# A change to a kernel

A Trainium2 kernel in raw Bass. Each change is traced through the code before it is run; then its result is given, and at the end why.

## The inputs

From the reference program:

~~~python
kernel_name = 'mk_gnn_resnorm_d4_gnn_r8_8b0f88'
~~~

The reference program's inputs, by name, type and shape:

~~~text
x: float32 [12500, 32]
src: int32 [212500]
dst: int32 [212500]
edge_attr_3: float32 [212500, 3]
L0_gnn_W1: float32 [32, 64]
L0_gnn_b1: float32 [64]
L0_gnn_W2: float32 [64, 64]
L0_gnn_b2: float32 [64]
L0_gnn_W3: float32 [64, 64]
L0_gnn_b3: float32 [64]
L0_gnn_W4: float32 [64, 32]
L0_gnn_b4: float32 [32]
L2_gnn_W1: float32 [64, 32, 32]
L2_gnn_R1: float32 [32, 32]
L2_gnn_b1: float32 [32]
L2_gnn_g1: float32 [32]
L2_gnn_be1: float32 [32]
L2_gnn_W2: float32 [64, 32, 32]
L2_gnn_R2: float32 [32, 32]
L2_gnn_b2: float32 [32]
L2_gnn_g2: float32 [32]
L2_gnn_be2: float32 [32]
L2_gnn_W3: float32 [64, 32, 32]
L2_gnn_R3: float32 [32, 32]
L2_gnn_b3: float32 [32]
L2_gnn_g3: float32 [32]
L2_gnn_be3: float32 [32]
L3_gnn_w: float32 [4, 32, 32]
L3_gnn_fc_w: float32 [1, 64]
L3_gnn_fc_b: float32 [1]
L3_gnn_bias: float32 [32]
~~~

## The kernel

This version passes the check below. Parts that the changes do not touch are left out, as marked.

~~~python
from contextlib import ExitStack
import concourse.bass as bass
from concourse import mybir
F32 = mybir.dt.float32
BF16 = mybir.dt.bfloat16
F16 = mybir.dt.float16
I32 = mybir.dt.int32
ALU = mybir.AluOpType
ACT = mybir.ActivationFunctionType
AX = mybir.AxisListType
P = 128
N = 12500
C = 32
HID = 64
NT = -(-N // P)
# ... lines 16 to 18 left out
G = 16
# ... lines 20 to 22 left out
SUBS = G // SUB
ET = 1664
RING = 4
TURNS = ET // (RING * G)
HALVES = RING * TURNS
WIN = P
BT = 7
# ... lines 30 to 32 left out
BLOCKS = NT // BT
# ... lines 34 to 39 left out
NEAR_TURNS = {"gin1": 13, "gin2": 8, "gcn1": 13, "gcn2": 13}
# ... lines 41 to 51 left out
KS = 4
K12 = KS * KS
BASIS = KS + K12
# ... lines 55 to 58 left out
WHOLE = (2, 5, 8, 11, BLOCKS)
# ... lines 60 to 64 left out
assert ET * P >= E and NT % BT == 0 and BLOCKS % 2 == 0 and ET % P == 0 and HALVES * G == ET
# ... lines 66 to 73 left out
    def __init__(self, sem, plan, lead=0, wide=None):
        self.sem, self.lead = sem, lead
# ... lines 76 to 87 left out
    def done(self, phase, k):
        return k + (self.bases[self.WAY[0]][phase] + self.lead + 1)
def build(nc, x, src_tile, dst_tile, dst_base, half_base, src_row, dst_ext, attr_tile, gW1, gb1, gW2, gb2, gW3, gb3,
          gW4, gb4, sW, sR, sb_, sg, sbe, aw, fc_w, fc_b, abias, out):
    ctx = ExitStack()
    with ctx:
        def sb(name, shape, dt=F32):
            return ctx.enter_context(nc.sbuf_tensor(name, shape, dt))
        def sem(name):
            return ctx.enter_context(nc.semaphore(name))
# ... lines 98 to 100 left out
        basis_d = nc.dram_tensor("basis_d", [P, ET * BASIS], F32).ap()
# ... lines 102 to 104 left out
        TABLE = {"gin1": x, "gin2": tab_h, "gcn1": tabs["gcn1"], "gcn2": tabs["gcn2"], "sp1": tabs["sp1"],
                 "sp2": tabs["sp2"], "sp3": tabs["sp3"], "collect": tab_att}
        ROW = {p: C for p in TABLE}
        ROW["gin2"], ROW["collect"] = HID, L3ROW
        PASSES = ["gin1", "gin2", "gcn1", "gcn2", "sp1", "sp2", "sp3", "collect", "apply"]
        SPLINE = ["sp1", "sp2", "sp3"]
# ... lines 111 to 125 left out
        firsts_of = sb("firsts_of", [33, ET], I32)
# ... lines 127 to 130 left out
        src_i = xc_flat[:, 2 * DT:3 * DT].bitcast(I32)
        low = xc_flat[:, 0:NT * HID // 2].bitcast(BF16).rearrange("p (t c) -> p t c", c=HID)
        staged_counts = nodes[:, 0:GROUP].bitcast(BF16).rearrange("p (s n) -> p s n", s=2)
        code_i = nodes[:, 0:CODES].bitcast(I32)
# ... lines 135 to 154 left out
        free_at = ET + HALVES
        self_row, own_row, dst_f = (xc_flat[:, free_at + j * MOST:free_at + (j + 1) * MOST] for j in range(3))
        assert free_at + 3 * MOST <= NT * C
        work = sb("work", [P, 11144])
# ... lines 159 to 164 left out
        bs = carve(2 * G * BASIS).rearrange("p (h t k) -> p h t k", h=2, k=BASIS)
# ... lines 166 to 211 left out
        half_prev = sb("half_prev", [1, HALVES + 1], I32)
        far = sb("far", [P, 1])
        far_i = sb("far_i", [1, 1], I32)
        seams = sb("seams", [P, len(STARTS) - 1])
        seam_i = sb("seam_i", [P, len(STARTS) - 1], I32)
        attr = sb("attr", [P, 2, G, 3])
        hat = sb("hat", [P, G, 3, KS])
        bas = sb("bas", [P, 2, G, BASIS])
# ... lines 220 to 222 left out
        iota_i = sb("iota_i", [P, GW], I32)
# ... lines 224 to 245 left out
        rw = sb("rw", [P, 3, P])
# ... lines 247 to 249 left out
        wh = sb("wh", [P, C])
        fcb = sb("fcb", [P, 1])
        v8r = sb("v8r", [P, SCAL])
        warm = sb("warm", [P, 1])
# ... lines 254 to 259 stand in the diff
        penr = sb("penr", [SCAL, P])
        carry = sb("carry", [SCAL, P + 1])
        init = sb("init", [P, SCAL])
        ps = ctx.enter_context(nc.psum_tensor("ps", [P, 8, 512], F32))
        oh_close = ps[:, 6, 0:2 * G * TW].rearrange("p (h t j) -> p h t j", h=2, j=TW)
# ... lines 265 to 267 left out
        halves, subs = HALVES, HALVES * SUBS
        AGGREGATES = [p for p in PASSES if p != "collect"]
        near_subs = {p: near_halves(p) * SUBS for p in LINEAR}
        every = {p: subs for p in AGGREGATES}
        made_u = {p: subs for p in SPLINE + ["apply"]}
        chunked = sum(SIZES) // G
        onehot_ready = Signal(sem("onehot_ready"), {**{p: near_halves(p) + 1 for p in LINEAR}, "apply": chunked},
                              wide={p: halves + (p in LINEAR) for p in AGGREGATES})
        sums_ready = Signal(sem("sums_ready"), {**near_subs, "apply": chunked * SUBS}, lead=RING * SUBS, wide=every)
        added = Signal(sem("added"), {p: SUB * near_subs[p] for p in LINEAR}, lead=2 * SUB,
                       wide={p: ET for p in AGGREGATES})
        u_ready = Signal(sem("u_ready"), {**made_u, "apply": chunked * SUBS}, lead=RING * SUBS, wide=made_u)
        ut_ps = Signal(sem("ut_ps"), {}, lead=2, wide={p: subs for p in SPLINE})
        ut_ready = Signal(sem("ut_ready"), {}, lead=2, wide={p: subs for p in SPLINE})
        z_ready = Signal(sem("z_ready"), {}, lead=4, wide={p: 2 * subs for p in SPLINE})
        y_ready = Signal(sem("y_ready"), {}, lead=4 * SUBS, wide={p: 2 * subs for p in SPLINE})
        msg_ready = Signal(sem("msg_ready"), {}, wide={p: 2 * subs for p in SPLINE})
        v_ready = Signal(sem("v_ready"), {p: ET for p in SPLINE}, lead=2 * G, wide={})
        mom_ps = Signal(sem("mom_ps"), {p: ET for p in SPLINE}, lead=8, wide={})
        mom_added = Signal(sem("mom_added"), {p: ET for p in SPLINE}, lead=8, wide={})
        mom_zero = Signal(sem("mom_zero"), {p: halves + RING for p in SPLINE}, wide={})
        agg_ps = Signal(sem("agg_ps"), {p: halves + 1 for p in SPLINE}, lead=2, wide={})
        agg_added = Signal(sem("agg_added"), {**{p: halves + 1 for p in SPLINE}, "apply": chunked}, lead=2, wide={})
# ... lines 291 to 305 left out
        basis_made = Signal(sem("basis_made"), {p: halves for p in SPLINE}, wide={})
        near_in = sem("near_in")
        near_made = sem("near_made")
        rows_turned_ps, rows_turned = sem("rows_turned_ps"), sem("rows_turned")
        tiles_turned_ps, tiles_turned = sem("tiles_turned_ps"), sem("tiles_turned")
# ... lines 311 to 316 stand in the diff
        rows_in = [sem("rows_in0"), sem("rows_in1")]
        rows_out = [sem(f"rows_out{r}") for r in range(RING)]
        attr_in = [sem("attr_in0"), sem("attr_in1")]
        bas_ready = Signal(sem("bas_ready"), {"gin1": halves}, lead=2)
        turn_chain = sem("turn_chain")
# ... lines 322 to 336 left out
        NODE = ["gin1", "gin2", "gcn1", "gcn2", "sp1", "sp2", "sp3", "apply"]
        HIDDEN = ["gin1", "gin2"]
        hid_ps = Signal(sem("hid_ps"), {p: BLOCKS for p in HIDDEN})
        hid_ready = Signal(sem("hid_ready"), {p: BLOCKS for p in HIDDEN}, lead=2)
        fm_ps = Signal(sem("fm_ps"), {"gin1": BLOCKS})
        out_ps = Signal(sem("out_ps"), {p: BLOCKS for p in NODE}, lead=2)
        out_done = Signal(sem("out_done"), {p: BLOCKS for p in NODE}, lead=4)
        fm_done = Signal(sem("fm_done"), {"gin1": BLOCKS}, lead=1)
        TURNED = ["x", "gin2", "gcn1", "sp1", "sp2", "sp3", "collect"]
        PROJ = ["sp1", "sp2", "sp3", "collect"]
        tstaged = Signal(sem("tstaged"), {p: BLOCKS for p in TURNED})
        turned_ps = Signal(sem("turned_ps"), {p: BLOCKS for p in TURNED}, lead=2)
        turned = Signal(sem("turned"), {p: BLOCKS for p in TURNED}, lead=2)
        proj_ps = Signal(sem("proj_ps"), {p: BLOCKS for p in PROJ}, lead=2)
        proj_done = Signal(sem("proj_done"), {p: BLOCKS for p in PROJ}, lead=2)
# ... lines 352 to 358 left out
        LEADS = {"pe": [sums_ready, ut_ps, z_ready, mom_ps, agg_ps, out_ps, turned_ps, proj_ps, cturn_ps],
                 "dve": [added, u_ready, y_ready, v_ready, mom_added, agg_added, bas_ready, out_done, proj_done,
# ... lines 361 to 379 left out
        def ring_uses(p, close, r):
            n = 0
            for q in PASSES[:PASSES.index(p)]:
                ring = ring_of(q, close)
                n += (near_halves(q) if close else halves) // ring if r < ring else 0
            return n
        def rows_landed(p, uses):
            return (SPLINE.index(p) * TURNS + uses) * (16 * SUB)
# ... lines 388 to 401 left out
        def near_plan(p):
            hpt = near_halves(p) // NEAR_TURNS[p]
            steps, left = [], [(j, s) for j in range(hpt) for s in range(SUBS)]
            for c in range(UPT * NCH):
                upto = (c + 1) * hpt * SUBS // (UPT * NCH)
                steps.append((divmod(c, NCH), [left.pop(0) for _ in range(upto - (hpt * SUBS - len(left)))]))
            return hpt, steps
        def hold(eng, name, s, value):
            eng.wait_ge(s, value)
            eng.sem_inc(held[name], 1)
        def rows(p, r):
            w = {"gin1": C + 4, "apply": L3ROW}.get(p) or ROW[p]
            return work[:, r * G * w:(r + 1) * G * w].rearrange("p (t c) -> p t c", c=w)
        def one_hot_rows(p):
            return oh if p in SPLINE or p == "apply" else oh_rows
        def acc_rows(p):
            return {"gin1": C + 1, "gin2": HID, "apply": P}.get(p, C)
        def flat(bank, n, rows_=P):
            return ps[0:rows_, bank:bank + -(-n // 512), :].rearrange("p b n -> p (b n)")[:, 0:n]
        STORES = ["gin2", "gcn1", "gcn2", "sp1", "sp2", "sp3", "collect"]
# ... lines 422 to 433 left out
        for l in range(3):
            for k0 in range(KS):
                LOADS.append((wk[k0 * C:(k0 + 1) * C, l, :, :], sW[l].rearrange("(k m) c o -> m c k o", m=KS)[k0]))
            for q in range(QT):
                LOADS.append((rw[q * C:(q + 1) * C, l, q * C:(q + 1) * C], sR[l]))
# ... lines 439 to 442 left out
        def _(sp):
            sp.dma_start(xn[:, :, :], x.rearrange("(t p) c -> p t c", p=P)).then_inc(xload, 16)
            for dst, src in ((target.bitcast(I32), dst_tile), (first_target.bitcast(I32), dst_base.broadcast_to([P, ET])),
                             (base[:, :], dst_base)):
                sp.dma_start(dst, src).then_inc(xload, 16)
            def store_table(p):
                n = STORES.index(p) + 1
                src = {"gin2": tb_h, "gcn1": tb, "gcn2": tb, "collect": tb_att}.get(p, xc[:, :, :])
# ... lines 451 to 454 left out
            def index_loads(p, close=True):
                near, ring = close and p in UNIT, ring_of(p, close)
                turns, hpt = (NEAR_TURNS[p], near_halves(p) // NEAR_TURNS[p]) if near else (TURNS, RING)
                first = DENSE[p] if near else 0
                if near and p == "gin1":
                    def load_idx(i, j):
                        r, use = j % ring, (hpt // ring) * i + j // ring
                        if not (isinstance(use, int) and use == 0):
                            sp.wait_ge(gathered[p][r], use * (16 * G))
                        sp.dma_start(idx[:, r, :],
                                     src_tile[:, bass.ds((hpt * i + j) * G + first, G)]).then_inc(idx_in[r], 16)
                    def turn_(i, ahead):
                        for o in range(STEPS):
                            if o < ahead:
                                load_idx(i, o + ring)
                    for h in range(2):
                        sp.dma_start(attr[:, h, :, :].rearrange("p t d -> p (t d)"),
                                     attr_tile[:, h * G * 3:(h + 1) * G * 3]).then_inc(attr_in[h], 16)
                    for j in range(ring):
                        load_idx(0, j)
                    with sp.Fori(0, turns - 1) as i:
# ... lines 476 to 504 stand in the diff
                                         edge_rows[:, bass.ds(tile0 * L3ROW, G * L3ROW)]).then_inc(rows_in[h], 16)
            sp.dma_start(src_i, src_tile[:, 0:DT]).then_inc(src_in, 16)
            def load_segments(q):
                n, e0 = SIZES[q], P * STARTS[q]
# ... lines 509 to 511 left out
                for dst, src in ((dst_row, dst_ext[1 + e0:1 + e0 + P * n]), (before_row, dst_ext[e0:e0 + P * n]),
                                 (after_row, dst_ext[2 + e0:2 + e0 + P * n]), (self_row, flat_src[e0:e0 + P * n])):
                    sp.dma_start(dst[:, 0:n].bitcast(I32), src.rearrange("(p e) -> p e", p=P)).then_inc(seg_in, 16)
            def load_rows(q, j):
                first, n, before = chunk_halves(q)
                k, m = first + j, before + j
                sp.wait_ge(u_ready.sem, u_ready.done("apply", SUBS * (m - 2) + SUBS - 1))
                sp.wait_ge(rows_out[k % RING], 16 * (k // RING + 1))
                sp.dma_start(weigh_in[:, m % 2, :, :].rearrange("p t c -> p (t c)"),
                             edge_rows[:, k * (G * L3ROW):(k + 1) * (G * L3ROW)]).then_inc(rows_in[m % 2], 16)
            def collect_in_chunks():
                sp.dma_start(xc_flat[:, 0:ET].bitcast(I32), dst_tile).then_inc(near_in, 16)
# ... lines 524 to 534 stand in the diff
                        if 0 <= late < n // 2:
                            load_rows(q, 2 * late)
                            load_rows(q, 2 * late + 1)
                        if late == n // 2:
                            load_segments(q + 1)
                q = len(STARTS) - 1
                for q_ in range(q):
                    first, n, _ = chunk_halves(q_)
                    late = max(0, HALVES - (first + n) - 8)
# ... lines 544 to 552 left out
            def rest(close):
# ... lines 554 to 558 left out
                for p in PASSES[1:-1]:
                    store_table(p)
                    if p == "sp1":
                        for h in range(2):
                            sp.wait_ge(bas_out[h], 16 * (HALVES // 2))
                    if p == "collect" and close:
                        collect_in_chunks()
                        continue
                    if p == "collect":
                        for dst, src in ((t1, dst_ext[1:1 + P * ET]), (pen_f, dst_ext[0:P * ET]),
                                         (pen_b, dst_ext[2:2 + P * ET])):
                            sp.dma_start(dst.bitcast(I32), src.rearrange("(p e) -> p e", p=P)).then_inc(seg_in, 16)
                        sp.dma_start(pen_self.bitcast(I32), src_row).then_inc(seg_in, 16)
                    index_loads(p, close)
                if not close:
                    sp.wait_ge(scal_copied.sem, scal_copied.done("collect", halves - 1))
                    for r in range(RING):
                        sp.wait_ge(rows_out[r], 16 * TURNS)
                    sp.wait_ge(table_ready, 2 * len(STORES) + 1)
                    index_loads("apply", close)
# ... lines 579 to 586 left out
        def _(pool):
            pool.memset(rw[:, :, :], 0.0).then_inc(rw_clear, 1)
# ... lines 589 to 594 left out
                               pattern=[[-1, P]], channel_multiplier=1).then_inc(consts, 1)
            pool.affine_select(out=real[:, :], in_=real[:, :], compare_op=ALU.is_ge, fill=0.0,
                               base=LAST_ROWS - 1, pattern=[[0, 1]], channel_multiplier=-1).then_inc(consts, 1)
            pool.iota(code_i, pattern=[[1, CODES]], base=0, channel_multiplier=0).then_inc(consts, 1)
# ... lines 599 to 604 stand in the diff
                        cols = slice(b * BN, (b + 1) * BN if b < BLOCKS - 1 else NP + WIN)
                        hold(pool, "pool", out_ps.sem, out_ps.done(before, b))
                        if p == "gin2":
                            pool.memset(acc[HID:P, cols], 0.0).then_inc(acc_clear, 1)
# ... lines 609 to 611 left out
                if p != "gin1":
                    hold(pool, "pool", stored, 32 * (STORES.index(p) + 1))
                else:
                    hold(pool, "pool", ones_set, 1)
# ... lines 616 to 621 stand in the diff
                            hold(pool, "pool", scal_copied.sem, scal_copied.done(p, k - RING))
# ... lines 623 to 633 stand in the diff
                    gathers(p, close)
            two_ways(pool, rest)
        @block.tensor
        def _(pe):
# ... lines 638 to 658 left out
            def kernels_product(p, k, s, half):
                u = 2 * (SUBS * k + s) + half
                hold(pe, "pe", ut_ready.sem, ut_ready.done(p, SUBS * k + s))
                pe.wait_ge(y_ready.sem, y_ready.done(p, u - 2))
                for q in range(2):
                    last = nc.tensor.matmul(ps[:, 2 + 2 * half + q, :], ut[:, s % 2, 2 * half + q, :],
                                            wk[:, SPLINE.index(p), :, :].rearrange("p k c -> p (k c)"),
# ... lines 666 to 670 left out
            def edge_pass(p):
                with pe.Fori(0, TURNS) as i:
                    for r in range(RING):
                        k, h = RING * i + r, r % 2
                        hold(pe, "pe", onehot_ready.sem, onehot_ready.done(p, k))
                        if p in SPLINE:
# ... lines 677 to 686 left out
                        elif p == "apply":
# ... lines 688 to 690 left out
                        else:
                            hold(pe, "pe", gathered[p][r], (i + 1) * (16 * G))
# ... lines 693 to 713 left out
            def piece_product(p, c, r, landed, sides):
                groups = UNIT[p] // OCT
                hold(pe, "pe", piece_in[r], landed * 16)
# ... lines 717 to 725 left out
            def near_gin1(p):
                hpt = near_halves(p) // NEAR_TURNS[p]
# ... lines 728 to 732 left out
                def turn_(i, first=False):
                    for o in range(STEPS):
                        for x, (j, s) in enumerate(gin1_subs(o)):
                            k, h, r = hpt * i + j, j % 2, j % 3
                            if s == 0:
                                hold(pe, "pe", onehot_ready.sem, onehot_ready.done(p, k))
                                hold(pe, "pe", gathered[p][r], ((hpt // 3) * i + (j // 3 + 1)) * (16 * G))
                            near_sums(p, k, h, s, lambda q: rows(p, r)[:, s * SUB + q, 0:acc_rows(p)])
                            for b in range(3 * x, min(3 * x + 3, OCT)):
                                build_counts(OCT * (STEPS * i + o) + b, b)
                            if piece_at(o, x, first) is not None:
                                dense(i, piece_at(o, x, first))
                pe.wait_ge(parts_ready, 1)
                turn_(0, first=True)
                with pe.Fori(1, NEAR_TURNS[p]) as i:
                    turn_(i)
            def near_pass(p):
                hpt, steps = near_plan(p)
                npr, n_in = PIECES[p], pieces_before(p)
                pe.wait_ge(parts_ready, list(UNIT).index(p) + 1)
                with pe.Fori(0, NEAR_TURNS[p]) as i:
                    for c, ((u, ch), subs_) in enumerate(steps):
# ... lines 755 to 759 left out
                        for j, s in subs_:
                            k, h, rr = hpt * i + j, j % 2, j % RING
                            if s == 0:
                                hold(pe, "pe", onehot_ready.sem, onehot_ready.done(p, k))
                                hold(pe, "pe", gathered[p][rr], ((hpt // RING) * i + (j // RING + 1)) * (16 * G))
                            near_sums(p, k, h, s, lambda q: rows(p, rr)[:, s * SUB + q, 0:acc_rows(p)])
            def moments(p):
                l = SPLINE.index(p)
# ... lines 768 to 776 left out
                with pe.Fori(0, TURNS) as i:
                    for r in range(RING):
                        k, kernel = RING * i + r, 0
                        for t in range(G):
# ... lines 781 to 783 left out
                            hold(pe, "pe", v_ready.sem, v_ready.done(p, n))
# ... lines 785 to 791 left out
                for kernel in range(K12):
                    times_kernel(HALVES, 0, kernel)
            def half_sums(p, q):
                first, n, before = chunk_halves(q)
                with pe.Fori(0, n // 2) as i:
# ... lines 797 to 808 left out
            def whole_blocks(q):
                _, n, before = chunk_halves(q)
                hold(pe, "pe", agg_added.sem, agg_added.done("apply", before + n - 1))
                for b in range(WHOLE[q - 1] if q else 0, WHOLE[q]):
                    hold(pe, "pe", out_done.sem, out_done.done("apply", b - 2))
# ... lines 814 to 818 left out
            def turn_rows(q):
                first, halves_, _ = chunk_halves(q)
                n, b = SIZES[q], SIZES[q] // P
                hold(pe, "pe", scal_copied.sem, scal_copied.done("collect", first + halves_ - 1))
# ... lines 823 to 844 left out
            def turn(name):
                proj = {"sp1": rw[:, 0, :], "sp2": rw[:, 1, :], "sp3": rw[:, 2, :], "collect": v8[:, :]}.get(name)
                with pe.Fori(0, BLOCKS // 2) as i:
# ... lines 848 to 861 left out
                    if proj is not None:
                        for h in range(2):
# ... lines 864 to 869 left out
                            last.then_inc(proj_ps.sem, 1)
# ... lines 871 to 877 left out
            def node_phase(p, close):
# ... lines 879 to 891 left out
                for b in range(BLOCKS):
# ... lines 893 to 899 left out
                    if p in HIDDEN and b + 1 < BLOCKS:
# ... lines 901 to 906 left out
                    for j in range(BT):
# ... lines 908 to 910 left out
                        elif p == "gin2":
                            last = nc.tensor.matmul(to(C), hid[0:HID, b % 2, j * P:(j + 1) * P], w4[:, :], start=True, stop=True)
                        elif p == "apply":
                            last = nc.tensor.matmul(to(C), tile(P, b, j), wh[:, :], start=True, stop=True)
                        elif close and p in UNIT:
# ... lines 916 to 923 left out
            def chunk_turns(name, n):
                with pe.Fori(0, n // 2) as i:
# ... lines 926 to 936 left out
            def rest(close):
# ... lines 938 to 948 left out
                for p in SPLINE:
# ... lines 950 to 954 left out
                turn("collect")
                if close:
                    for q in range(len(STARTS)):
# ... lines 958 to 960 left out
                        half_sums("apply", q)
                        whole_blocks(q)
                else:
# ... lines 964 to 966 left out
                    edge_pass("apply")
                    node_phase("apply", close)
            two_ways(pe, rest, [asked])
        @block.scalar
        def _(act):
# ... lines 972 to 982 left out
            def turn(name):
                with act.Fori(0, BLOCKS // 2) as i:
                    for h in range(2):
                        b = 2 * i + h
                        hold(act, "act", turned_ps.sem, turned_ps.done(name, b))
                        if name in PROJ:
                            hold(act, "act", proj_ps.sem, proj_ps.done(name, b - 2))
# ... lines 990 to 993 left out
            def hidden(p):
# ... lines 995 to 1002 left out
                for b in range(BLOCKS):
# ... lines 1004 to 1009 left out
                    if b + 1 < BLOCKS:
                        relu(b + 1)
            def store_basis():
                with act.Fori(0, HALVES // 2) as i:
                    for h in range(2):
                        k = 2 * i + h
                        act.wait_ge(bas_ready.sem, bas_ready.done("gin1", k))
                        act.dma_start(basis_d[:, bass.ds(k * (G * BASIS), G * BASIS)],
                                      bas[:, h, :, :].rearrange("p t k -> p (t k)")).then_inc(bas_out[h], 16)
            def store_counts():
# ... lines 1020 to 1027 left out
                def turn_(i, first=False, last=False):
                    for o in range(STEPS):
                        k, h = STEPS * i + o, o % 2
                        if first and o == FIRST_DENSE:
                            load_piece(0, 0)
                            load_piece(0, 1)
                        for b in range(OCT):
                            if b == SUB + 1:
                                act.wait_ge(bas_ready.sem, bas_ready.done("gin1", k))
                                act.dma_start(basis_d[:, bass.ds(k * (G * BASIS), G * BASIS)],
                                              bas[:, h, :, :].rearrange("p t k -> p (t k)")).then_inc(bas_out[h], 16)
                                if not (last and o >= STEPS - 2):
                                    act.dma_start(attr[:, h, :, :].rearrange("p t d -> p (t d)"),
                                                  attr_tile[:, bass.ds((k + 2) * (G * 3), G * 3)]).then_inc(attr_in[h], 16)
                            hold(act, "act", built.sem, built.done("gin1", OCT * k + b))
                            if b == 0:
                                hold(act, "act", counts_out[h], 16 * (STEPS // 2) * i + 16 * (o // 2 + 1))
                            out_ = staged_counts[:, h, :].rearrange("p (q m t w) -> p q m t w", q=3, t=OCT, w=LW)
                            nc.scalar.activation(out_[:, :, :, b, :],
                                                 ps[:, 3 * (b % 2):3 * (b % 2) + 3, 0:CODES // 3]
                                                 .rearrange("p q (m w) -> p q m w", w=LW), ACT.Copy).then_inc(evicted.sem, 1)
                            c = piece_at(o, b // SLOTS, first) if b % SLOTS == SLOTS - 1 or b == OCT - 1 else None
                            if c is not None and c + 2 < NCH:
                                load_piece(i, c + 2)
                            elif c is not None and not first and not last:
                                load_piece(i + 1, NCH - 1 - c)
                        act.wait_ge(evicted.sem, evicted.done("gin1", OCT * k + OCT - 1))
                        act.dma_start(counts_d[bass.ds(k, 1), :, :, :].rearrange("g c p n -> p (g c) n"),
                                      staged_counts[:, h, :].rearrange("p (c n) -> p c n", c=NCH)).then_inc(counts_out[h], 16)
                    if first:
                        load_piece(1, 1)
                        load_piece(1, 0)
                turn_(0, first=True)
                with act.Fori(1, NEAR_TURNS["gin1"] - 1) as i:
                    turn_(i)
                turn_(NEAR_TURNS["gin1"] - 1, last=True)
            def load_counts(p):
                groups, npr = UNIT[p] // OCT, PIECES[p]
                with act.Fori(0, NEAR_TURNS[p]) as i:
# ... lines 1067 to 1072 left out
            def copy_turned_rows(p):
                with act.Fori(0, HALVES // 2) as i:
# ... lines 1075 to 1081 left out
            def clear_moments(p):
# ... lines 1083 to 1086 left out
                with act.Fori(0, TURNS) as i:
# ... lines 1088 to 1090 left out
            def collect():
                with act.Fori(0, TURNS) as i:
                    for r in range(RING):
                        k = RING * i + r
                        hold(act, "act", gathered["collect"][r], (i + 1) * (16 * G))
                        act.dma_start(edge_rows[:, bass.ds(k * (G * L3ROW), G * L3ROW)],
                                      rows("collect", r).rearrange("p t c -> p (t c)")).then_inc(rows_out[r], 16)
                        nc.scalar.activation(tilech[:, :, bass.ds(k * G, G)],
                                             rows("collect", r)[:, :, C:L3ROW].rearrange("p t c -> p c t"),
                                             ACT.Copy).then_inc(scal_copied.sem, 1)
            def collect_in_chunks():
                def keep(k):
                    r, got = k % RING, []
                    hold(act, "act", gathered["collect"][r], (k // RING + 1) * (16 * G))
                    act.dma_start(edge_rows[:, k * (G * L3ROW):(k + 1) * (G * L3ROW)],
                                  rows("collect", r).rearrange("p t c -> p (t c)")).then_inc(rows_out[r], 16)
                    for q in range(len(STARTS)):
                        first, n, _ = chunk_halves(q)
                        if first <= k < first + n:
                            to = tile_of[q % 2][:, :, (k - first) * G:(k - first + 1) * G]
                            last = nc.scalar.activation(to, rows("collect", r)[:, :, C:L3ROW].rearrange("p t c -> p c t"), ACT.Copy)
# ... lines 1112 to 1130 left out
                for q in range(len(STARTS)):
                    done = sum(chunk_halves(q)[:2]) - 1
                    if q:
                        late.setdefault(min(done, HALVES - 1), []).append((lambda q_: root(C), q))
                    for wait, job in ((0, rows_out_of_ps), (5, exponentials), (7, weights_out_of_ps)):
                        late.setdefault(min(done + wait, HALVES - 1), []).append((job, q))
                for k in range(HALVES):
# ... lines 1138 to 1140 left out
            def chunk_turns(name, n):
                with act.Fori(0, n // 2) as i:
# ... lines 1143 to 1160 left out
            def rest(close):
# ... lines 1162 to 1179 left out
                for p in SPLINE:
                    turn(p)
                    hold(act, "act", proj_ps.sem, proj_ps.done(p, BLOCKS - 1))
# ... lines 1183 to 1185 left out
                turn("collect")
                if close:
                    collect_in_chunks()
                else:
                    collect()
# ... lines 1191 to 1197 left out
        def _(dve):
# ... lines 1199 to 1206 left out
            class TurnLink:
# ... lines 1208 to 1214 left out
                def close(self, turns):
                    assert self.k == self.n
                    turn_base[0] += self.n * turns
# ... lines 1218 to 1229 left out
            def centre(tiles=slice(0, NT), of=yn, square=None):
                y, n = of[:, tiles, :], tiles.stop - tiles.start
                square = sq[:, tiles, :] if square is None else square
                link(v.tensor_reduce(stat[:, tiles], y, axis=AX.X, op=ALU.add))
                link(v.scalar_tensor_tensor(y, over_features(stat[:, tiles], n), -1.0 / C, y, ALU.mult, ALU.add))
                link(v.tensor_tensor(square, y, y, ALU.mult))
                link(v.tensor_reduce(stat[:, tiles], square, axis=AX.X, op=ALU.add))
# ... lines 1237 to 1240 left out
            def whole_blocks(q):
                first, upto = (WHOLE[q - 1] if q else 0), WHOLE[q]
                for b in range(first, upto):
                    tiles = slice(b * BT, (b + 1) * BT)
                    hold(dve, "dve", out_ps.sem, out_ps.done("apply", b))
# ... lines 1246 to 1248 left out
                    dve.wait_ge(out_done.sem, out_done.done("apply", b))
# ... lines 1250 to 1260 left out
            def batch_norm(l):
                last, cols = NT - 1, (lambda a: a.rearrange("p t c -> p c t"))
                link(v.tensor_scalar(yn[:, last, :], yn[:, last, :], real[:, :], None, ALU.mult))
                ask_pe(v.tensor_reduce(colsum[:, :], cols(yn), axis=AX.X, op=ALU.add))
# ... lines 1265 to 1268 left out
                ask_pe(v.tensor_reduce(colsum[:, :], cols(sq), axis=AX.X, op=ALU.add))
# ... lines 1270 to 1276 left out
                if l < len(SPLINE) - 1:
# ... lines 1278 to 1280 left out
            def turn(name):
                src = {"x": xn[:, :, :], "gin2": tb, "gcn1": tb, "collect": xn[:, :, :]}.get(name, xc[:, :, :])
                with dve.Fori(0, BLOCKS // 2) as i:
# ... lines 1284 to 1287 left out
                    if name in PROJ:
                        for h in range(2):
                            b = 2 * i + h
                            dve.wait_ge(proj_ps.sem, proj_ps.done(name, b))
                            if name == "collect":
                                got = ps[:, 4 + h, 0:BT * SCAL].rearrange("p (t c) -> p t c", c=SCAL)
                                ins = v.tensor_scalar(tb_att[:, bass.ds(b * BT, BT), C:L3ROW], got, 1.0, None, ALU.mult)
                            else:
                                got = ps[:, 4 + h, 0:BT * C].rearrange("p (t c) -> p t c", c=C)
                                bias = sbr[:, SPLINE.index(name), :].unsqueeze(1).broadcast_to([P, BT, C])
                                ins = v.tensor_tensor(rn[:, bass.ds(b * BT, BT), :], got, bias, ALU.add)
                            ins.then_inc(proj_done.sem, 1)
                if name in PROJ:
                    dve.wait_ge(proj_done.sem, proj_done.done(name, BLOCKS - 1))
                else:
                    dve.wait_ge(turned.sem, turned.done(name, BLOCKS - 1))
            def node_phase(p, close):
# ... lines 1305 to 1312 left out
                for b in range(BLOCKS):
# ... lines 1314 to 1319 left out
                    elif p == "gin2":
                        v.tensor_tensor(yn[:, tiles, :], got, b4r[:, :].unsqueeze(1).broadcast_to([P, BT, C]),
                                        ALU.add).then_inc(out_done.sem, 1)
                    elif p == "apply":
# ... lines 1324 to 1326 left out
                    elif close and p in UNIT:
                        scale, dst = {"gcn1": (dinv2, tb), "gcn2": (dinv, yn)}[p]
                        for t0, n in ((0, SUB), (SUB, BT - SUB)):
                            parts = ps[:, 2 * (b % 4) + t0 // SUB, 0:n * 3 * C].rearrange("p (t q c) -> p t c q", q=3, c=C)
                            ins = v.tensor_reduce(dst[:, b * BT + t0:b * BT + t0 + n, :], parts, axis=AX.X, op=ALU.add)
# ... lines 1332 to 1338 left out
                    if p in ("gin2", "apply"):
# ... lines 1340 to 1342 left out
                    if p in ("gin1", "gcn1") and b == BLOCKS // 2 - 1:
                        dve.wait_ge(out_done.sem, out_done.done(p, b))
                        table()
                dve.wait_ge(out_done.sem, out_done.done(p, BLOCKS - 1))
# ... lines 1347 to 1383 left out
            def weight_rows(p, k, h, r, s, close=False, turn=None):
                g, t0 = SUBS * k + s, s * SUB
                if p == "apply":
                    hold(dve, "dve", sums_ready.sem, sums_ready.done(p, g - 2))
                    wts = tilech[:, 0:HEADS, bass.ds(k * G + t0, SUB)].rearrange("p h t -> p t h")
                else:
                    if close:
                        hold(dve, "dve", mom_ps.sem, mom_ps.done(p, SUB * (g - 2) + SUB - 1))
                        hold(dve, "dve", landed[r][s], rows_landed(p, turn + 1))
                    else:
                        hold(dve, "dve", ut_ps.sem, ut_ps.done(p, g - 2))
                    wts = near_basis[:, h, t0:t0 + SUB, :] if close else bs[:, h, t0:t0 + SUB, 0:KS]
# ... lines 1396 to 1398 left out
            def messages(p, k, h, s, half, tl):
# ... lines 1400 to 1402 left out
                v.tensor_tensor(zb[:, half, :, :, :], z,
                                bs[:, h, t0:t0 + 2, KS:].unsqueeze(3).broadcast_to([P, 2, K12, C]),
                                ALU.mult).then_inc(y_ready.sem, 1)
                dve.wait_ge(y_ready.sem, y_ready.done(p, u))
                v.tensor_reduce(msg[:, s % 2, 2 * half:2 * half + 2, :],
                                zb[:, half, :, :, :].rearrange("p t k c -> p t c k"),
                                axis=AX.X, op=ALU.add).then_inc(msg_ready.sem, 1)
# ... lines 1410 to 1477 left out
            def near_gin1(p):
                hpt = near_halves(p) // NEAR_TURNS[p]
# ... lines 1480 to 1484 left out
                def turn_(i, tl, first=False):
                    for o in range(STEPS):
                        n = OCT * (STEPS * i + o)
                        for b in range(4):
                            code_one_hots(n + b, b)
                        make_basis(tl, (STEPS // 2) * i + o // 2, o % 2)
                        for x, (j, s) in enumerate(gin1_subs(o)):
                            k = hpt * i + j
                            add_near(p, k, s, firsts_from(k * G + (s * SUB + DENSE[p]), SUB))
                            if s == 0:
                                near_one_hots(p, k + 1, (j + 1) % 2)
                            if x < 2:
                                code_one_hots(n + 4 + 2 * x, 4 + 2 * x)
                                code_one_hots(n + 5 + 2 * x, 5 + 2 * x)
                            pos = SLOTS * o + x
                            if not first and pos < UNIT[p] // OCT:
                                add_dense(i - 1, [pos], SUB * (SUBS * hpt * i + (pos + 1)))
# ... lines 1502 to 1523 left out
            def near_pass(p):
                hpt, steps = near_plan(p)
                turns = NEAR_TURNS[p]
# ... lines 1527 to 1531 left out
                def turn_(i, first=False):
                    n_added = 0
                    for (u, ch), subs_ in steps:
                        if 1 <= ch <= UNIT[p] // OCT and not (first and u == 0):
                            add_octs(UPT * i + (u - 1), (u - 1) % UPT, [ch - 1], SUB * (SUBS * hpt * i + n_added))
                        for j, s in subs_:
                            k = hpt * i + j
                            add_near(p, k, s, firsts_from(k * G + (s * SUB + DENSE[p]), SUB))
                            if s == 0:
                                near_one_hots(p, k + 1, (j + 1) % 2)
                            n_added += 1
                dve.wait_ge(acc_clear, BLOCKS * list(UNIT).index(p))
# ... lines 1544 to 1564 left out
            def moments(p):
# ... lines 1566 to 1569 left out
                def rows_here(i, r):
                    hold(dve, "dve", basis_in[r % 2], (2 * i + (r // 2 + 1)) * 16 + 16 * (HALVES // 2) * SPLINE.index(p))
                    v.tensor_copy(near_basis[:, r % 2, :, :], bs[:, r % 2, :, 0:KS]).then_inc(basis_made.sem, 1)
                    dve.wait_ge(basis_made.sem, basis_made.done(p, RING * i + r))
                def one_hot_basis(k, h, t):
# ... lines 1575 to 1577 left out
                    v.tensor_tensor(vb[:, t % SUB:t % SUB + 2, :, :],
                                    bs[:, h, t:t + 2, KS:].unsqueeze(3).broadcast_to([P, 2, K12, TW]),
                                    oh_close[:, h, t:t + 2, :].unsqueeze(2).broadcast_to([P, 2, K12, TW]),
                                    ALU.mult).then_inc(v_ready.sem, 2)
# ... lines 1582 to 1594 left out
                def turn_(i, last):
                    for r in range(RING):
                        k, h, after = RING * i + r, r % 2, (r + 1) % RING
                        more = not (last and r == RING - 1)
                        if more:
                            close_one_hots(k + 1, 1 - h)
                        dve.load(regs, offs[0:1, bass.ds(k * G, G)])
                        places = [dve.snap(r, min_val=0, max_val=GW - 1) for r in regs]
                        hold(dve, "dve", mom_zero.sem, mom_zero.done(p, k + 1))
                        for t in range(G):
                            add_moments(k, r, t, places[t])
                            pair = t + SUB - 1
                            if t % 2 == 1 and pair < G:
                                one_hot_basis(k, h, pair)
                            elif t % 2 == 1 and more:
                                one_hot_basis(k + 1, 1 - h, pair - G)
                            s = t // SUB
                            if t % SUB == SUB - 1 and s + 2 < SUBS:
                                weight_rows(p, k, h, r, s + 2, close=True, turn=i)
                            elif t % SUB == SUB - 1 and more:
                                weight_rows(p, k + 1, 1 - h, after, s + 2 - SUBS, close=True, turn=i + (r + 1) // RING)
                            if t == G - SUB - 2 and more:
                                rows_here(i + (r + 1) // RING, after)
                        add_aggregate(k, h)
# ... lines 1619 to 1810 left out
            def rest(close):
# ... lines 1812 to 1844 left out
                dve.wait_ge(fm_done.sem, fm_done.done("gin1", BLOCKS - 1))
# ... lines 1846 to 1892 left out
                else:
                    penalties()
                    for r in range(RING):
                        dve.wait_ge(rows_out[r], 16 * TURNS)
                    dve.wait_ge(scal_copied.sem, scal_copied.done("collect", halves - 1))
# ... lines 1898 to 1922 left out
        "src_tile": src_pad.reshape(ET, P).T,
# ... lines 1924 to 1946 left out
~~~

## The check

Each version is built for the chip and then run in the instruction-level simulator with its race detector on. The run must end, and the outputs must be finite and agree with the reference within bounds. A version can fail by a data race, a semaphore race, a deadlock, NaN or inf, wrong values, a read of memory that it has not written, or a refusal by the build. The simulator fills memory that was never written with NaN and refuses most reads of bytes that still belong to an earlier tile.

## Change 1, to the kernel above

~~~diff
--- before.py
+++ after.py
@@ -254,6 +254,7 @@
         v8 = sb("v8", [P, QT * SCAL])
         abr = sb("abr", [P, C])
         idx = sb("idx", [P, RING, G], I32)
+        places_of = rw.rearrange("p l n -> p (l n)")[:, 0:2 * RING * G].bitcast(I32).rearrange("p (r t) -> p r t", t=G)
         car = sb("car", [P, SCAL])
         pen8 = sb("pen8", [P, SCAL])
         carr = sb("carr", [SCAL, P])
@@ -311,6 +312,7 @@
         exp_asked, exp_done, alpha_made = sem("exp_asked"), sem("exp_done"), sem("alpha_made")
         scal_copied = Signal(sem("scal_copied"), {"collect": halves}, lead=RING)
         idx_in = [sem(f"idx_in{r}") for r in range(RING)]
+        places_in = [sem(f"places_in{r}") for r in range(2 * RING)]
         basis_in = [sem("basis_in0"), sem("basis_in1")]
         gathered = {p: [sem(f"got_{p}{r}") for r in range(RING)] for p in TABLE if p not in SPLINE}
         landed = [[sem(f"landed{r}{s}") for s in range(SUBS)] for r in range(RING)]
@@ -476,29 +478,40 @@
                         turn_(i, hpt)
                     turn_(turns - 1, hpt - ring)
                     return
+                if p in SPLINE:
+                    def next_idx(i, j):
+                        r = j % RING
+                        for s in range(SUBS):
+                            sp.wait_ge(landed[r][s], rows_landed(p, i + j // RING))
+                        sp.dma_start(idx[:, r, :], src_tile[:, bass.ds((RING * i + j) * G, G)]).then_inc(idx_in[r], 16)
+                    def turn_(i, last=False):
+                        for j in range(RING):
+                            k, h = RING * i + j, j % 2
+                            if not (last and j == RING - 1):
+                                next_idx(i, j + 1)
+                            if close:
+                                sp.wait_ge(v_ready.sem, v_ready.done(p, G * (k - 2) + G - 1))
+                            else:
+                                sp.wait_ge(y_ready.sem, y_ready.done(p, 2 * SUBS * (k - 2) + 2 * SUBS - 1))
+                            sp.dma_start(bs[:, h, :, :].rearrange("p t k -> p (t k)"),
+                                         basis_d[:, bass.ds(k * (G * BASIS), G * BASIS)]).then_inc(basis_in[h], 16)
+                    next_idx(0, 0)
+                    with sp.Fori(0, TURNS - 1) as i:
+                        turn_(i)
+                    turn_(TURNS - 1, last=True)
+                    return
                 with sp.Fori(0, turns) as i:
                     for j in range(hpt):
                         k, r, h = hpt * i + j, j % ring, j % 2
                         tile0 = k * G + first
                         use = (hpt // ring) * i + j // ring
-                        if p in SPLINE:
-                            for s in range(SUBS):
-                                sp.wait_ge(landed[r][s], rows_landed(p, use))
-                        elif p != "apply":
+                        if p != "apply":
                             sp.wait_ge(gathered[p][r], use * (16 * G))
-                        if p != "apply":
                             sp.dma_start(idx[:, r, :], src_tile[:, bass.ds(tile0, G)]).then_inc(idx_in[r], 16)
                         if p == "gin1":
                             sp.wait_ge(bas_ready.sem, bas_ready.done(p, k - 2))
                             sp.dma_start(attr[:, h, :, :].rearrange("p t d -> p (t d)"),
                                          attr_tile[:, bass.ds(tile0 * 3, G * 3)]).then_inc(attr_in[h], 16)
-                        if p in SPLINE:
-                            if close:
-                                sp.wait_ge(v_ready.sem, v_ready.done(p, G * (k - 2) + G - 1))
-                            else:
-                                sp.wait_ge(y_ready.sem, y_ready.done(p, 2 * SUBS * (k - 2) + 2 * SUBS - 1))
-                            sp.dma_start(bs[:, h, :, :].rearrange("p t k -> p (t k)"),
-                                         basis_d[:, bass.ds(tile0 * BASIS, G * BASIS)]).then_inc(basis_in[h], 16)
                         if p == "apply":
                             sp.wait_ge(u_ready.sem, u_ready.done(p, SUBS * (k - 2) + SUBS - 1))
                             sp.dma_start(rows(p, h).rearrange("p t c -> p (t c)"),
@@ -524,11 +537,16 @@
                 sp.dma_start(xc_flat[:, ET:ET + HALVES].bitcast(I32),
                              half_base.broadcast_to([P, HALVES])).then_inc(near_in, 16)
                 load_segments(0)
+                def load_places(k):
+                    if k >= 2 * RING:
+                        sp.wait_ge(gathered["collect"][k % RING], (k // RING - 1) * (16 * G))
+                    sp.dma_start(places_of[:, k % (2 * RING), :], src_tile[:, k * G:(k + 1) * G])\
+                      .then_inc(places_in[k % (2 * RING)], 16)
+                for k in range(RING):
+                    load_places(k)
                 for k in range(HALVES):
-                    r, use = k % RING, k // RING
-                    if use:
-                        sp.wait_ge(gathered["collect"][r], use * (16 * G))
-                    sp.dma_start(idx[:, r, :], src_tile[:, k * G:(k + 1) * G]).then_inc(idx_in[r], 16)
+                    if k + RING < HALVES:
+                        load_places(k + RING)
                     for q in range(len(STARTS) - 1):
                         first, n, _ = chunk_halves(q)
                         late = k - (first + n) - 8
@@ -599,6 +617,8 @@
             def gathers(p, close=True):
                 near, ring = close and p in UNIT, ring_of(p, close)
                 turns, hpt = (NEAR_TURNS[p], near_halves(p) // NEAR_TURNS[p]) if near else (TURNS, RING)
+                if close and p == "collect":
+                    turns, hpt = TURNS // 2, 2 * RING
                 if near and p != "gin1":
                     before = LINEAR[LINEAR.index(p) - 1]
                     for b in range(BLOCKS):
@@ -616,6 +636,8 @@
                 with pool.Fori(0, turns) as i:
                     for j in range(hpt):
                         k, r, use = hpt * i + j, j % ring, (hpt // ring) * i + j // ring
+                        if p in SPLINE and j == RING - 1:
+                            hold(pool, "pool", proj_ps.sem, proj_ps.done(p, BLOCKS - 1))
                         if p in SPLINE:
                             hold(pool, "pool", u_ready.sem, u_ready.done(p, SUBS * (k - RING) + SUBS - 1))
                         elif p == "collect":
@@ -623,11 +645,16 @@
                             hold(pool, "pool", rows_out[r], 16 * use)
                         else:
                             hold(pool, "pool", sums_ready.sem, sums_ready.done(p, SUBS * (k - ring) + SUBS - 1))
-                        hold(pool, "pool", idx_in[r], (use + 1) * 16 + 16 * ring_uses(p, close, r))
+                        if close and p == "collect":
+                            hold(pool, "pool", places_in[j], (i + 1) * 16)
+                            where = places_of[:, j, :]
+                        else:
+                            hold(pool, "pool", idx_in[r], (use + 1) * 16 + 16 * ring_uses(p, close, r))
+                            where = idx[:, r, :]
                         for t in range(G):
                             pool.indirect_dma_start(
                                 out=rows(p, r)[:, t, 0:ROW[p]], out_offset=None, in_=TABLE[p],
-                                in_offset=bass.IndirectOffsetOnAxis(ap=idx[:, r, t:t + 1], axis=0),
+                                in_offset=bass.IndirectOffsetOnAxis(ap=where[:, t:t + 1], axis=0),
                             ).then_inc(landed[r][t // SUB] if p in SPLINE else gathered[p][r], 16)
             def rest(close):
                 for p in PASSES[:-1]:
~~~

### Trace

1. Hunks, in order.
 - 254: `places_of`, an int32 view [P, 8, 16] over the first 128 columns of `rw`.
 - 311: eight semaphores `places_in`.
 - 476: SP's loop for `sp1..sp3` is rewritten. The index load for half k+1 is issued ahead of the basis load for half k, and the last turn is peeled. The generic loop loses its SPLINE branches.
 - 524: close collect loads its indices through `load_places` into 8 slots, 4 ahead.
 - 599: close collect on Pool gets `turns, hpt = 13, 8`.
 - 616: Pool holds on `proj_ps` at `j == RING - 1` in spline passes.
 - 623: Pool waits on `places_in[j]` and reads `places_of`.

2. Constants. NT = 98, BLOCKS = 14, TURNS = 1664/64 = 26, HALVES = 104. `for t0, n in ((0, SUB), (SUB, BT - SUB))` and `vb[:, t % SUB:t % SUB + 2` fit SUB = 4, SUBS = 4. `rows_landed` is then (index·26 + uses)·64.

3. The view. `rw` is [P, 3, P] fp32, 384 columns; 2·4·16 = 128 columns is exactly layer 0. `rw` is created at line 246, before the view. The bitcast keeps four bytes per element, and the split (8, 16) covers 128. `rw.rearrange` is called on the tensor itself, not on `rw[:, :, :]`; whether the handle takes it is not shown in the printed code, and nothing printed contradicts it. No SBUF is added.

4. Who else uses layer 0? Pool's memset and the `LOADS` entries write it early. PE reads it in `turn`, where `"sp1": rw[:, 0, :]`; sp2 and sp3 use layers 1 and 2, and collect uses `v8`. SP writes it in `collect_in_chunks`, after `store_table("collect")` and after all spline index loads. The spline passes' `landed` and `v_ready` waits on SP put sp1 long behind: `v_ready` in sp1 comes from DVE after its `turn("sp1")`, which ends on `proj_done`, which follows `proj_ps` of block 13, hence PE's last read of layer 0. SP's basis load for k = 2 of sp1 waits for such a `v_ready`. That is the chain ordering PE's read before SP's write. The non-close way never touches `places_of`.

5. Spline index loads, first trip. Issue order: idx0, idx1, bs0, idx2, bs1, idx3, bs2, idx4, bs3. `next_idx(0, 4)` gives r = 0, uses 1, columns 64..79: half 4. It waits for `landed[0][s] >= (index·26+1)·64`, which is gather 0 fully landed, so its offsets have been read. Middle trip i = 12, j = 3: half 52, slot 0, uses 13; correct. Last: Fori covers i = 0..24, ending with `next_idx(24, 4)` = half 100. `turn_(25, last=True)` issues halves 101, 102, 103 and skips the fourth. Total 104, end column 1664. Pool's `(use + 1) * 16 + 16 * ring_uses` still matches 26 loads a slot.

6. Can the new order hang? Before bs k, SP now needs gather k-3 landed. Gather k-3 needs `u_ready` of half k-7, which needs only bs up to k-7. In `moments`, DVE at half k needs bs k+1; SP first needs gather k-2, whose holds go back to half k-6. No cycle. The non-close way has the same distances on SP and Pool, with `y_ready` of k-2 instead of `v_ready`.

7. What did the old order guard? Load idx3 used to follow bs2, whose wait `v_ready.done(p, 15)` meant DVE had begun the pass. Now idx3 follows only bs1, whose wait asks `v_ready.done(p, -1)`, satisfied by the previous pass. So gather 3 could write `rows(p, 3)`, work columns 1536..2047, while the projection turn still runs. Anything in `work` used by that turn (carving left out) would be exposed. The new hold `proj_ps.done(p, BLOCKS - 1)` waits for PE to finish the turn; ACT gates its own moment clearing on the same value. ACT's staging writes are behind PE's reads through the turn's signals. Slots 0 to 2 were never gated by this pass: their old extra waits, bs0 and bs1, asked only for the previous pass. In sp1 these are met by the leads, so nothing is lost there. Whether some other tenant of columns 1536..2047 is live until DVE's first half is decided in left-out lines.

8. Can the new hold deadlock? PE's `turn(p)` precedes its edge or moment pass, and needs DVE and ACT in their own `turn(p)`, none of which waits for gather 3. The value is constant, so it is already met on trips 1..25; only `held` gains increments, like every other hold.

9. Same-slot semaphores in splines. `idx_in[r]` gets its next increment only after the gather behind Pool's wait has landed. `basis_in[h]` keeps its gate on half k-2. No two loads share a semaphore in flight.

10. Collect, SP side. Prologue: halves 0..3, no waits. Loop k = 0..3 loads 4..7 without waits, into fresh slots. k = 4 loads half 8 into slot 0, waiting for `gathered[0] >= (2-1)·256`: gather 0 landed, the right reader. k = 50 loads half 54, slot 6, `gathered[2] >= 12·256`: gathers 2, 6, ..., 46, twelve of them, the last being the old reader of slot 6. k = 99 loads half 103, slot 7, `gathered[3] >= 24·256`: gather 95. All exact.

11. Could the count of `gathered[r]` be filled by a later gather? Half k-4's gather needs `rows_out[r] >= 16 * use`, whose store ACT issues after holding on the full count of gather k-8. The increments do not mix.

12. Waits removed. For k = 4..99 the old wait `gathered[r] >= k//4·256` equals the new one, since (k+4)//4 - 1 = k//4. For k = 100..103 no wait is left. What follows there is `load_rows`, with its own `u_ready` and `rows_out` waits, and `load_segments`, whose lines 509 to 511 are left out; the old wait spoke of gathers, and `load_rows` carries the real gate `rows_out[k % RING], 16 * (k // RING + 1)`.

13. Collect, Pool side. i = 0..12, j = 0..7: k = 8i + j, r = j % 4 (assuming the ring of 4 SP uses), use = 2i + j//4. i = 6, j = 5: k = 53, r = 1, use 13 = 53//4. Last k = 103, use 25. `places_in[j] >= (i+1)·16`: slot j receives its (i+1)-th load for half 8i + j. ACT's `k // RING + 1` agrees. The next load into slot j waits for the gather of half 8i + j, which is after Pool's wait. The offset operand stays int32 [P, 1].

14. Semaphores. The printed families (gathered 20, landed 16, the signals, rings and singles) do not settle the total with eight more; the exact number cannot be formed.

15. Weighing. Counts, slots and bounds come out exact, and no cycle appears. The riskiest new access is gather 3 writing `rows(p, 3)` early in a spline pass, closed by `hold(pool, "pool", proj_ps.sem, proj_ps.done(p, BLOCKS - 1))`; next is the reuse of `rw` layer 0, closed by sp1's `v_ready` wait on SP. What remains is a hidden tenant of that work region. The forecast is a pass.

Verdict before the run: it passes the check (chance of passing: 80 in 100).

### Result

The version passed the check. It also gave the right result on a Trainium2 chip.

## Why change 1 passed

A near version failed with a data race:

~~~text
RaceCondition: Single-core race (core 0)
WRITE(work) without proper synchronization with prior op READ(work) which is PE instruction #16763, but this WRITE is only synchronized with PE instructions through #16710. The current op is SDMA packets on SWDGE queue 0 (qPoolDynamic) engines 0,1,2,3,4,5,6,7,8,9,10,11,12,13,14,15 (#3992 on engine 0).
Prior Instruction I-11600 :  PE Matmult wait:S[proj_done]>=R[PE_tmp_11597] out=[dt.float32@ps_set+2048:[[4096, 128], [1, 128]]] in=[dt.float32@rw_set:[[384, 128], [1, 128]], dt.float32@work_set+1792:[[11144, 128], [1, 128]]] start_tensor_calc=True stop_tensor_calc=True tile_size=(128, 128) tile_position=(0, 0) 
[cut]
~~~

From that version to this one:

~~~diff
--- before.py
+++ after.py
@@ -637,4 +637,6 @@
                     for j in range(hpt):
                         k, r, use = hpt * i + j, j % ring, (hpt // ring) * i + j // ring
+                        if p in SPLINE and j == RING - 1:
+                            hold(pool, "pool", proj_ps.sem, proj_ps.done(p, BLOCKS - 1))
                         if p in SPLINE:
                             hold(pool, "pool", u_ready.sem, u_ready.done(p, SUBS * (k - RING) + SUBS - 1))
~~~

The risky edit is SP's reordering in the spline passes. In the kernel before the change the index load for half 3 followed the basis load for half 2, which waits for `v_ready.done(p, 15)` in the close way, or a `y_ready` value of half 0 in the other. DVE raises either only after its `turn(p)`, which ends on `proj_done` of the last block. Now `next_idx(i, j + 1)` puts index load 3 ahead of that basis load. Of the basis loads' waits only those of halves 0 and 1, at most `v_ready.done(p, -1)`, come before it, and the previous pass or the lead meets those.

The line that restores the order is `hold(pool, "pool", proj_ps.sem, proj_ps.done(p, BLOCKS - 1))` at `j == RING - 1`. PE raises `proj_ps` from its projection matmuls.

The near version lacks exactly this hold. Its message names a PE matmul reading `work_set+1792`, 128 columns, with `rw_set` at offset 0 (the sp1 projection) into `ps_set+2048`, bank 4. `rows(p, 3)` covers columns 1536 to 2047, so a gather of half 3 is likely the SWDGE write. It was ordered with PE only through #16710, before #16763. That this write needs proper synchronization with the earlier read comes from the message.

The `places_of` slots are refilled behind `gathered` of half k - 8.

The trace in hindsight. The forecast was right. Step 7 decided it: it found the lost `v_ready.done(p, 15)` gate, the exposed columns 1536..2047, and the hold that closes them. Recounted and correct: 26 index loads per slot, `done(p, -1)` for half 1, twelve gathers before half 54, and `24·256` before half 103. Step 7's remark about ACT's moment clearing, the carving of `work`, step 12's `load_segments`, step 14's semaphore total and step 3's `rw.rearrange` rested on left-out lines or a guess. The pass settles the build doubts of steps 3 and 14. The near version's message shows that the staging in `work` overlaps slot 3; the pass shows no race left there under the simulator's detector.

To carry over. When a prefetch is moved ahead of another load on the same queue, list the waits of the load it overtakes and check whether they also kept the consumer's writes off a buffer shared with the previous phase. Here a wait meant for the basis buffer had also held back a gather into `work`.
